# Early loading of the first expert weight tiles on the SP queue, and spacing between the Pool engine's scatter DMAs

A Trainium2 kernel in raw Bass, reviewed for correctness before it was run.

## The reference

~~~python
import numpy as np
import jax
import jax.numpy as jnp
def _softmax(x, axis=-1):
    return jax.nn.softmax(x, axis=axis)
def _gelu(x):
    return jax.nn.gelu(x, approximate=True)
def _silu(x):
    return jax.nn.silu(x)
def _sigmoid(x):
    return jax.nn.sigmoid(x)
def _layernorm(x, axis=-1, eps=1e-05):
    m = jnp.mean(x, axis=axis, keepdims=True)
    v = jnp.var(x, axis=axis, keepdims=True)
    return (x - m) / jnp.sqrt(v + eps)
def _scatter_add(tgt, idx, src, axis=0):
    return tgt.at[idx].add(src)
def _segment_sum(src, seg, n):
    return jax.ops.segment_sum(src, seg, n)
kernel_name = 'mk_flamingo_gated_d1_seqx_r8_3669c9'
def setup_inputs(seed: int=0):
    np.random.seed(seed)
    _w = jnp.asarray
    def _rec_inputs():
        import jax
        import jax.numpy as jnp
        _rk = jax.random.key(seed)
        x = 7.22e-05 + 1 * jax.random.normal(jax.random.fold_in(_rk, 1), (32, 128, 128), jnp.float32)
        _lenS = 128 - jax.random.randint(jax.random.fold_in(_rk, 7), (32,), 0, max(1, 128 // 4) + 1, jnp.int32)
        _lenS2 = 120 - jax.random.randint(jax.random.fold_in(_rk, 8), (32,), 0, max(1, 120 // 4) + 1, jnp.int32)
        _ctx_1024P = jax.random.normal(jax.random.fold_in(_rk, 11), (32, 16, 128), jnp.float32)
        _ctx_1024c = jax.random.dirichlet(jax.random.fold_in(_rk, 511), 0.3 * jnp.ones((16,), jnp.float32), (32, 120))
        _ctx_1024t = jnp.einsum('bsk,bkd->bsd', _ctx_1024c, _ctx_1024P)
        _ctx_1024t = _ctx_1024t * jax.lax.rsqrt(jnp.mean(jnp.square(_ctx_1024t)) + 1e-12) * 0.953939
        ctx_1024 = 4.13588e-05 + 0.999923 * (_ctx_1024t + 0.3 * jax.random.normal(jax.random.fold_in(_rk, 611), (32, 120, 128), jnp.float32))
        _validS = jnp.arange(128)[None, :] < _lenS[:, None]
        _validS2 = jnp.arange(120)[None, :] < _lenS2[:, None]
        _causal = jnp.tril(jnp.ones((128, 128), dtype=bool))
        mask_SxS2_ik0 = jnp.where(jnp.broadcast_to(_validS2[0:1, :], (128, 120)), 0, 1).astype(jnp.int32)
        _g = jax.random.normal(jax.random.fold_in(_rk, 9001), (2, 1), jnp.float32)
        _g = jnp.sign(_g) * jnp.maximum(jnp.abs(_g), 1.0) + (_g == 0) * 1.0
        g_xattn = _g[0]
        g_ffn = _g[1]
        return (x, ctx_1024, mask_SxS2_ik0, g_xattn, g_ffn)
    x, ctx_1024, mask_SxS2_ik0, g_xattn, g_ffn = _rec_inputs()
    def _L0_xattn_setup():
        import jax, jax.numpy as jnp
        import numpy as np
        D_MODEL = 128
        N_HEADS = 16
        D_K = D_MODEL // N_HEADS
        B, L = (4, 256)
        key = jax.random.key(seed)
        ks = jax.random.split(key, 12)
        s_in = 1.0 / np.sqrt(D_MODEL)
        inp = {'Q': jax.random.normal(ks[0], (B, L, D_MODEL), jnp.float32), 'K': jax.random.normal(ks[1], (B, L, D_MODEL), jnp.float32), 'V': jax.random.normal(ks[2], (B, L, D_MODEL), jnp.float32), 'attn_mask': jnp.tril(jnp.ones((L, L), jnp.int32)), 'Wq': jax.random.normal(ks[3], (D_MODEL, D_MODEL), jnp.float32) * s_in, 'bq': jnp.zeros((D_MODEL,), jnp.float32), 'Wk': jax.random.normal(ks[4], (D_MODEL, D_MODEL), jnp.float32) * s_in, 'bk': jnp.zeros((D_MODEL,), jnp.float32), 'Wv': jax.random.normal(ks[5], (D_MODEL, D_MODEL), jnp.float32) * s_in, 'bv': jnp.zeros((D_MODEL,), jnp.float32), 'Wo': jax.random.normal(ks[6], (D_MODEL, D_MODEL), jnp.float32) * s_in, 'bo': jnp.zeros((D_MODEL,), jnp.float32)}
        return inp
    _L0_xattn_all = _L0_xattn_setup()
    _L0_xattn_in = {k: v for k, v in _L0_xattn_all.items() if k in ('Wq', 'bq', 'Wk', 'bk', 'Wv', 'bv', 'Wo', 'bo')}
    del _L0_xattn_all
    def _L0_ffn_setup():
        import jax, jax.numpy as jnp
        import numpy as np
        D_MODEL = 128
        D_FF = 512
        N_EXPERTS = 8
        TOP_K = 2
        S, B = (256, 4)
        key = jax.random.key(seed)
        ks = jax.random.split(key, 7)
        sc_in = 1.0 / np.sqrt(D_MODEL)
        sc_ff = 1.0 / np.sqrt(D_FF)
        return {'x': jax.random.normal(ks[0], (S, B, D_MODEL), dtype=jnp.float32), 'gate_w': jax.random.uniform(ks[1], (D_MODEL, N_EXPERTS), jnp.float32, -sc_in, sc_in), 'gate_b': jnp.zeros((N_EXPERTS,), jnp.float32), 'w1': jax.random.uniform(ks[2], (N_EXPERTS, D_MODEL, D_FF), jnp.float32, -sc_in, sc_in), 'b1': jax.random.uniform(ks[3], (N_EXPERTS, D_FF), jnp.float32, -sc_in, sc_in), 'w2': jax.random.uniform(ks[4], (N_EXPERTS, D_FF, D_MODEL), jnp.float32, -sc_ff, sc_ff), 'b2': jax.random.uniform(ks[5], (N_EXPERTS, D_MODEL), jnp.float32, -sc_ff, sc_ff)}
    _L0_ffn_all = _L0_ffn_setup()
    _L0_ffn_in = {k: v for k, v in _L0_ffn_all.items() if k in ('gate_w', 'gate_b', 'w1', 'b1', 'w2', 'b2')}
    del _L0_ffn_all
    return {'x': x, 'ctx_1024': ctx_1024, 'mask_SxS2_ik0': mask_SxS2_ik0, 'g_xattn': g_xattn, 'g_ffn': g_ffn, 'L0_xattn_Wq': _L0_xattn_in['Wq'], 'L0_xattn_bq': _L0_xattn_in['bq'], 'L0_xattn_Wk': _L0_xattn_in['Wk'], 'L0_xattn_bk': _L0_xattn_in['bk'], 'L0_xattn_Wv': _L0_xattn_in['Wv'], 'L0_xattn_bv': _L0_xattn_in['bv'], 'L0_xattn_Wo': _L0_xattn_in['Wo'], 'L0_xattn_bo': _L0_xattn_in['bo'], 'L0_ffn_gate_w': _L0_ffn_in['gate_w'], 'L0_ffn_gate_b': _L0_ffn_in['gate_b'], 'L0_ffn_w1': _L0_ffn_in['w1'], 'L0_ffn_b1': _L0_ffn_in['b1'], 'L0_ffn_w2': _L0_ffn_in['w2'], 'L0_ffn_b2': _L0_ffn_in['b2']}
def reference(x, ctx_1024, mask_SxS2_ik0, g_xattn, g_ffn, L0_xattn_Wq, L0_xattn_bq, L0_xattn_Wk, L0_xattn_bk, L0_xattn_Wv, L0_xattn_bv, L0_xattn_Wo, L0_xattn_bo, L0_ffn_gate_w, L0_ffn_gate_b, L0_ffn_w1, L0_ffn_b1, L0_ffn_w2, L0_ffn_b2):
    import jax
    import jax.numpy as jnp
    def _L0_xattn_ref(Q, K, V, Wq, bq, Wk, bk, Wv, bv, Wo, bo, attn_mask):
        import jax, jax.numpy as jnp
        import numpy as np
        D_MODEL = 128
        N_HEADS = 16
        D_K = D_MODEL // N_HEADS
        B, L = (4, 256)
        Bq, Lq, D = Q.shape
        Lk = K.shape[1]
        q = (Q @ Wq.T + bq).reshape(Bq, Lq, N_HEADS, D_K).transpose(0, 2, 1, 3)
        k = (K @ Wk.T + bk).reshape(Bq, Lk, N_HEADS, D_K).transpose(0, 2, 1, 3)
        v = (V @ Wv.T + bv).reshape(Bq, Lk, N_HEADS, D_K).transpose(0, 2, 1, 3)
        scores = jnp.einsum('bhqd,bhkd->bhqk', q, k) / jnp.sqrt(jnp.float32(D_K))
        mask = attn_mask[None, None, :, :]
        scores = jnp.where(mask == 0, jnp.float32(-jnp.inf), scores)
        attn = jax.nn.softmax(scores, axis=-1)
        out = jnp.einsum('bhqk,bhkd->bhqd', attn, v)
        out = out.transpose(0, 2, 1, 3).reshape(Bq, Lq, D)
        return out @ Wo.T + bo
    def _L0_ffn_ref(x, gate_w, gate_b, w1, b1, w2, b2):
        import jax, jax.numpy as jnp
        import numpy as np
        D_MODEL = 128
        D_FF = 512
        N_EXPERTS = 8
        TOP_K = 2
        S, B = (256, 4)
        s, b, d = x.shape
        T = s * b
        x_flat = x.reshape(T, d)
        scores = x_flat @ gate_w + gate_b
        topk_vals, topk_idx = jax.lax.top_k(scores, TOP_K)
        topk_probs = jax.nn.softmax(topk_vals, axis=-1)
        tok = jnp.arange(T)[:, None]
        combine_w = jnp.zeros((T, N_EXPERTS), x.dtype).at[tok, topk_idx].add(topk_probs)
        h = jax.nn.relu(jnp.einsum('td,edf->etf', x_flat, w1) + b1[:, None, :])
        y = jnp.einsum('etf,efd->etd', h, w2) + b2[:, None, :]
        out = jnp.einsum('te,etd->td', combine_w, y)
        return out.reshape(s, b, d)
    x = x + jnp.tanh(g_xattn[0]) * _L0_xattn_ref(_layernorm(x, axis=-1), ctx_1024, ctx_1024, L0_xattn_Wq, L0_xattn_bq, L0_xattn_Wk, L0_xattn_bk, L0_xattn_Wv, L0_xattn_bv, L0_xattn_Wo, L0_xattn_bo, mask_SxS2_ik0)
    x = x + jnp.tanh(g_ffn[0]) * _L0_ffn_ref(_layernorm(x, axis=-1), L0_ffn_gate_w, L0_ffn_gate_b, L0_ffn_w1, L0_ffn_b1, L0_ffn_w2, L0_ffn_b2)
    return x
_drawn_inputs = setup_inputs
def setup_inputs(seed=0):
    import zlib
    import numpy as np
    out = dict(_drawn_inputs(seed))
    spreads = {'L0_xattn_bq': (0.0, 0.279),
     'L0_xattn_bk': (0.0, 0.8),
     'L0_xattn_bv': (0.0, 0.1),
     'L0_xattn_bo': (0.0, 0.1),
     'L0_ffn_gate_b': (0.0, 0.1)}
    factors = {'L0_ffn_b1': 4.807, 'L0_ffn_b2': 3.967}
    for name, (base, spread) in spreads.items():
        noise = np.random.default_rng([zlib.crc32(name.encode()), seed]).standard_normal(out[name].shape)
        drawn = base * np.exp(spread * noise) if base else spread * noise
        out[name] = jnp.asarray(drawn.astype(out[name].dtype))
    for name, factor in factors.items():
        out[name] = (out[name] * factor).astype(out[name].dtype)
    return out
~~~

## The kernel before

This version passed the check below.

Parts that the change does not touch are left out, as marked.

~~~python
from contextlib import ExitStack
import concourse.bass as bass
from concourse import mybir
F32 = mybir.dt.float32
F32R = mybir.dt.float32r
I32 = mybir.dt.int32
U32 = mybir.dt.uint32
ALU = mybir.AluOpType
ACT = mybir.ActivationFunctionType
AX_X = mybir.AxisListType.X
B, LQ, D = 32, 128, 128
LK = 120
NH, DK = 16, 8
NE, FF = 8, 512
NC = FF // 128
GB = 4
NG = B // GB
HG = 4
NHG = NH // HG
NP = GB * NHG
TOK = GB * LQ
KEYS = GB * LK
EPS = 1e-5
MASKED = -1e30
NR = GB * NG + 6
EXTRAS = {0: (("V", 0), ("C", 1)), 1: (("K", 1), ("PROJ", -1)),
          2: (("Z", 1), ("Q", 1)), 3: (("Z2", -1), ("GATE", -1))}
FIRST = ("C", "K", "Z", "Q", "V")
SCATTERS = {0: (-3, (3,)), 1: (-2, (0,)), 2: (-2, (1,)), 3: (-2, (2,))}
LAST_SCATTERS = {0: (), 1: (0,), 2: (1,), 3: (2, 3)}
SB = (6, 2)
NB = len(SB)
SB0 = [sum(SB[:b]) for b in range(NB)]
LAST = [SB0[b] + SB[b] for b in range(NB)]
TS = 256
TH = TS // 128
FULL = (2 * SB[0] * TOK - NE * (TS - 1)) // TS
NTB = [FULL, max((2 * NG * TOK + NE * (TS - 1)) // TS - FULL, (2 * SB[1] * TOK + 2 * NE * (TS - 1)) // TS)]
N0 = [sum(NTB[:b]) for b in range(NB + 1)]
NTM = max(NTB)
CAP = NG * TOK
NJ = CAP // TS
ROWS = NE * CAP + NE * TS
W_B1 = FF + NC * D
W_B2 = W_B1 + NC
WROW = W_B2 + D
NW = 4
NZ = 6
ROUTE_1, ROUTE = 4, 17
R_COUNT = 10
R_POS = 13
NTAB = 13
ZW, Z_TOK, Z_EXP = D + 4, D, D + 1
NYO = 10
NDP = NYO + 4
TRASH = 2 + NDP * TS
UB = GB // 2
NU = B // UB
NYG = 6
NPT = 8
ZROW = 8 * ZW
NIT = 48
LEAD = TH + 1
OPENING = ((-2, (0, 1)), (-1, (2,))) if TH == 2 else ((-1, (0, 1)),)
SUBS = [2 * TH * (n + 1) for n in NTB]
CA = NC // TH
PAIRS = 4
DRAIN_PAIRS = {32: 4, 33: 4, 34: 4, 35: 4, 36: 4, 37: 4}
NEVER = 10 ** 6
def round_plan():
    subs, pre, k = {}, {}, 0
    for b in range(NB):
        j, k = 0, max(k, GB * (LAST[b] + 1) + 4)
        if k < NR:
            pre[k] = b
        while j < SUBS[b] and k < NR:
            n = 2 * DRAIN_PAIRS.get(k, PAIRS)
            subs[k] = [(b, i) for i in range(j, min(j + n, SUBS[b]))]
            j, k = j + n, k + 1
    return subs, pre
PLAN, PRE = round_plan()
ROUND_OF = {key: k for k, keys in PLAN.items() for key in keys}
PLANNED = [sum(1 for key in ROUND_OF if key[0] == b) for b in range(NB)]
FIRST_SUB = min(PLAN, default=B)
LAST_U = min(NHG * (FIRST_SUB - 1) + 1, NHG * B - 1)
STEPS = [(b, i) for b in range(NB) for i in [o[0] for o in OPENING] + list(range(SUBS[b] // 2))]
STEP = {key: m for m, key in enumerate(STEPS)}
LATE = B + 1
LATE_ROUND = B
# ... lines 90 to 95 left out
ZT_THROUGH = [sum(1 for key in STEPS[:m + 1] if rows_in(*key)) for m in range(len(STEPS))]
YO_THROUGH = [sum(1 for key in STEPS[:m + 1] if rows_out(key[1]) is not None) for m in range(len(STEPS))]
STEP_OF_ROWS = {(b, q): m for m, (b, i) in enumerate(STEPS) for q in rows_in(b, i)}
# ... lines 99 to 102 left out
LATE_STEP = min(m for m, key in enumerate(STEPS) if step_round(*key) >= LATE_ROUND)
LATE_U = min(TH * N0[b] + i for b in range(NB) for i in range(TH * NTB[b]) if ROUND_OF.get((b, 2 * i), NEVER) >= LATE)
# ... lines 105 to 110 left out
def tile_of(n):
    b = max(b for b in range(NB) if N0[b] <= n)
    return b, n - N0[b]
def rows_of(q):
# ... lines 115 to 120 left out
def sb_of(F):
    return max(b for b in range(NB) if SB0[b] <= F)
def entries_of(k):
    G, p = divmod(k, GB)
    found = []
    for one in EXTRAS[p]:
        F = G + one[1] if one else -1
# ... lines 128 to 141 left out
ENTRY = entry_order()
# ... lines 143 to 145 left out
def at(group, per_group, k):
    return group * per_group + k
def wait(eng, sem, value):
    if value > 0:
        eng.wait_ge(sem, value)
def build(nc, x, ctx, mask, g_x, g_f, wq, bq, wk, bk, wv, bv, wo, bo, gate_w, gate_b, w1, b1, w2, b2,
          ident, sel, iota, hmask, out):
    with ExitStack() as es:
        def sb(name, shape, dt=F32):
            return es.enter_context(nc.sbuf_tensor(name, shape, dt))
        def ps(name):
            return es.enter_context(nc.psum_tensor(name, [128, 512], F32))
        def sem(name):
            return es.enter_context(nc.semaphore(name))
        zs = nc.dram_tensor("zs", [ROWS, ZW], F32, kind="Internal").ap()
        res = nc.dram_tensor("res", [TRASH + 2 * B * LQ, D], F32, kind="Internal").ap()
        wpk = nc.dram_tensor("wpk", [NE, 128, WROW], F32, kind="Internal").ap()
        b2d = nc.dram_tensor("b2d", [NE, D], F32, kind="Internal").ap()
        X = sb("X", [128, B, D])
        ctx_sb = sb("ctx_sb", [LK, B, D])
        I = sb("I", [128, 128])
# ... lines 167 to 216 left out
        Q = sb("Q", [128, 2, TOK])
# ... lines 218 to 222 left out
        P = sb("P", [128, 4, HG, LK])
        PT = sb("PT", [LK, NPT, HG * LQ])
        orec = sb("orec", [128, LQ])
        OT = sb("OT", [128, 2, TOK])
# ... lines 227 to 240 left out
        CU = sb("CU", [128, B + 1, NE], F32R)
# ... lines 242 to 251 left out
        used = sb("used", [128, NE + 1])
        first = sb("first", [128, NB])
        tend = sb("tend", [128, NE, NE])
        end8 = sb("end8", [128, NE])
        icmp = sb("icmp", [128, NTM, NE])
        imul = sb("imul", [128, NTM, NE])
        exf = sb("exf", [128, NB, NTM])
        stf = sb("stf", [128, NTM])
        rowa = sb("rowa", [128, NTM])
        rowt = sb("rowt", [128, NTM])
        tab = sb("tab", [128, NB, 2, NTM], I32)
        wbuf = sb("wbuf", [128, NW, WROW])
        zin = sb("zin", [128, NZ, TH, ZW])
        zT = sb("zT", [128, 2, TS])
        H = sb("H", [128, 2, NC, TS])
        yo = sb("yo", [128, NYO, TH, D])
        dpos = sb("dpos", [128, NDP, TH], U32)
        dsum = sb("dsum", [128, NDP, TH])
        own_i = sb("own_i", [128, NDP * TH], I32)
        own = sb("own", [128, NDP, TH])
        yg = sb("yg", [128, NYG, UB, 2, D])
        spare = sb("spare", [128, 1])
        Sb = [ps(f"S{g}") for g in range(NHG)]
        Tb = ps("T")
        Eb = ps("E")
        Ob = ps("O")
        Ub = ps("U")
        in_first = sem("in_first")
        in_const = sem("in_const")
        in_x = [sem(f"in_x{r}") for r in range(2)]
        in_ctx = [sem(f"in_ctx{r}") for r in range(3)]
        b2t_done = sem("b2t_done")
        b2d_done = sem("b2d_done")
        wpk_done = sem("wpk_done")
        zs_clear = sem("zs_clear")
        out_done = sem("out_done")
        prep_dve = sem("prep_dve")
        prep_pool = sem("prep_pool")
        tanh_done = sem("tanh_done")
        const_done = sem("const_done")
        bvo_ready = sem("bvo_ready")
# ... lines 293 to 312 left out
        route_step = sem("route_step")
        rank_read = sem("rank_read")
        ediff_done = sem("ediff_done")
        pw_step = sem("pw_step")
        table_step = sem("table_step")
        tot_read = sem("tot_read")
        used_step = sem("used_step")
        scat = [sem(f"scat{r}") for r in range(2)]
        w_in = [sem(f"w_in{r}") for r in range(NW)]
        z_in = [sem(f"z_in{r}") for r in range(NZ)]
        zt_done = sem("zt_done")
        u_ready = sem("u_ready")
        h_done = sem("h_done")
        y_ready = sem("y_ready")
        yo_done = sem("yo_done")
        dsum_done = sem("dsum_done")
        y_out = [sem(f"y_out{r}") for r in range(NYO)]
        yg_in = [sem(f"yg_in{r}") for r in range(NYG)]
        comb_first = sem("comb_first")
        weighed = sem("weighed")
        comb_done = sem("comb_done")
        block = es.enter_context(nc.Block())
        N_FIRST = 16 * 8
        N_CONST = 16 * 10
        N_WPK = 16 * (NE + 3)
        X_PARTS = ((GB, 2 * GB), (2 * GB, B))
        C_PARTS = ((0, GB), (GB, 2 * GB), (2 * GB, B))
        def group_x(G):
            return X[:, G * GB:(G + 1) * GB, :]
        def batch_x(G, i):
            return X[:, G * GB + i, :]
        def bank(*key):
            return Sb[ENTRY[key]] if ENTRY[key] < NHG else Eb
        def ranked(eng, F):
            if riding(F):
                eng.wait_ge(rank_read, sum(1 for f in range(F + 1) if riding(f)))
            else:
# ... lines 350 to 365 left out
        def stored(eng, tiles):
            for r in range(NYO):
                wait(eng, y_out[r], 16 * TH * ((tiles - r + NYO - 1) // NYO))
        def unit_x(u):
            return X[:, u * UB:(u + 1) * UB, :]
        @block.sync
        def _(sp):
# ... lines 373 to 386 left out
                c0, c1 = C_PARTS[r + 1]
                sp.dma_start(ctx_sb[:, c0:c1, :], ctx[c0:c1].rearrange("b k d -> k b d")).then_inc(in_ctx[r + 1], 16)
            sp.wait_ge(prep_pool, 4)
            sp.dma_start(zs.rearrange("(p n r) d -> p n (r d)", p=128, r=ZROW // ZW),
                         zero[:].unsqueeze(1).broadcast_to((128, ROWS // 128 * ZW // ZROW, ZROW))).then_inc(zs_clear, 16)
            sp.dma_start(wpk[:, :, 0:FF], w1).then_inc(wpk_done, 16)
            for e in range(NE):
                sp.dma_start(wpk[e, :, FF:W_B1].rearrange("p (c d) -> p c d", c=NC),
                             w2[e].rearrange("(c p) d -> p c d", p=128)).then_inc(wpk_done, 16)
            sp.dma_start(wpk[:, :, W_B1:W_B2].rearrange("e p c -> p e c"),
                         b1.rearrange("p (e c) -> p e c", e=NE)).then_inc(wpk_done, 16)
            sp.wait_ge(b2t_done, 1)
            sp.dma_start(b2d, b2t[:]).then_inc(b2d_done, 16)
            sp.wait_ge(b2d_done, 16)
            sp.dma_start(wpk[:, :, W_B2:WROW].rearrange("e p d -> p e d"),
                         b2d.partition_broadcast(128)).then_inc(wpk_done, 16)
            def load_w(n):
                b, i = tile_of(n)
                wait(sp, yo_done, TH * (n - NW + 1))
                e = sp.value_load(tab[0:1, b, 1, i:i + 1], min_val=0, max_val=NE - 1)
                sp.dma_start(wbuf[:, n % NW, :], wpk[bass.ds(e, 1)].squeeze(0)).then_inc(w_in[n % NW], 16)
            def load_z(n):
                b, i = tile_of(n)
                if i == 0:
                    sp.wait_ge(table_step, NTAB * (b + 1))
                    for q in range(2):
                        sp.wait_ge(scat[q], 16 * 2 * GB * ((LAST[b] + 1 - q) // 2))
                if n >= NZ:
                    c, j = tile_of(n - NZ)
                    sp.wait_ge(zt_done, ZT_THROUGH[STEP_OF_ROWS[c, TH * j + TH - 1]])
                row = sp.value_load(tab[0:1, b, 0, i:i + 1], min_val=0, max_val=ROWS - TS)
                sp.dma_start(zin[:, n % NZ, :, :], zs[bass.ds(row, TS)].rearrange("(h p) d -> p h d", p=128)
                             ).then_inc(z_in[n % NZ], 16)
            def load_results(u):
                if u >= NYG:
                    sp.wait_ge(comb_done, u - NYG + 1)
                sp.dma_start(yg[:, u % NYG, :, :, :].rearrange("p i k d -> p (i k) d"),
                             res[TRASH:].rearrange("(p c) d -> p c d", p=LQ)[:, 2 * UB * u:2 * UB * (u + 1), :]
                             ).then_inc(yg_in[u % NYG], 16)
            def result(u):
                sp.wait_ge(comb_done, u + 1)
                sp.dma_start(out[u * UB:(u + 1) * UB].rearrange("b q d -> q b d"), unit_x(u)).then_inc(out_done, 16)
            sp.wait_ge(wpk_done, N_WPK)
            w_next = z_next = 0
            for b in range(NB):
                for i in range(NTB[b]):
                    known = N0[b + 1]
                    if b + 1 < NB and ROUND_OF.get((b, 2 * TH * (i + 1) - 1), NEVER) > GB * (LAST[b + 1] + 1) + 1:
                        known = N0[b + 2]
                    while z_next < min(N0[b] + i + NZ, known) or w_next < min(N0[b] + i + NW, known):
                        if z_next < min(N0[b] + i + NZ, known):
                            load_z(z_next)
                            z_next += 1
                        if w_next < min(N0[b] + i + NW, known):
                            load_w(w_next)
                            w_next += 1
            stored(sp, N0[NB])
            for u in range(NU):
                load_results(u)
                if u >= NYG - 1:
                    result(u - NYG + 1)
            for u in range(NU - NYG + 1, NU):
                result(u)
            sp.wait_ge(out_done, 16 * NU)
        @block.tensor
        def _(pe):
# ... lines 453 to 469 left out
            def k_entry(G):
                a = entry("K", G)
                freed(pe, "C", G)
                mm(a[:, 0:KEYS], wk_sb[:].rearrange("p g r -> p (g r)"), cT[:], start=True, stop=True).then_inc(e_ready, 1)
            def q_entry(G):
                a = entry("Q", G)
                freed(pe, "Z", G)
                mm(a[:], wq_sb[:].rearrange("p g r -> p (g r)"), z1T[:], start=True, stop=True).then_inc(e_ready, 1)
            def v_entry(G):
                a = entry("V", G)
                freed(pe, "C", G)
                for i in range(GB):
                    last = mm(a[0:LK, i * D:(i + 1) * D], cT[:, i * LK:(i + 1) * LK], wv_sb[:], start=True, stop=True)
                last.then_inc(e_ready, 1)
            def add_mask(n):
# ... lines 485 to 488 left out
                mm(Sb[n % NHG][:, 0:HG * LK].rearrange("p (j k) -> p j k", j=HG), I_r[:],
                   mb_r[:].unsqueeze(1).broadcast_to((128, HG, LK)), start=True, stop=False)
            def scores(k):
                G, i = divmod(k, GB)
# ... lines 493 to 495 left out
                for g in range(NHG):
                    r = slice(32 * g, 32 * g + 32)
                    mm(Sb[g][:, 0:HG * LK].rearrange("p (j k) -> p j k", j=HG), Q[r, G % 2, i * LQ:(i + 1) * LQ],
                       Kb[r, G % 2, :, i * LK:(i + 1) * LK], start=False, stop=True,
                       tile_position=(32 * g, 0)).then_inc(s_ready, 1)
            def transposes(n):
# ... lines 502 to 507 left out
            def steps_read():
                if begun["step"] is not None:
                    wait(pe, yo_done, YO_THROUGH[begun["step"]])
                    wait(pe, zt_done, ZT_THROUGH[begun["step"]])
            def values(k):
                G, i = divmod(k, GB)
# ... lines 514 to 524 left out
            def sums(k):
# ... lines 526 to 532 left out
                F = rank_with(k)
# ... lines 534 to 536 left out
            def proj_entry(G):
                a = entry("PROJ", G)
                pe.wait_ge(o_free, at(G, GB, GB) + 1)
                for i in range(GB):
                    last = mm(a[:, i * D:(i + 1) * D], OT[:, G % 2, i * LQ:(i + 1) * LQ], wo_sb[:], start=True, stop=True)
                last.then_inc(e_ready, 1)
            def z2_entry(F):
# ... lines 544 to 548 left out
            def gate_entry(F):
                a = entry("GATE", F)
                freed(pe, "Z2", F)
                for i in range(GB):
                    last = mm(a[:, i * NE:(i + 1) * NE], z2T[:, i * LQ:(i + 1) * LQ], wg_sb[:], start=True, stop=True)
                last.then_inc(e_ready, 1)
            def ranks(F, a):
                c0 = F * GB
                pe.wait_ge(route_step, at(F, ROUTE, R_COUNT))
                mm(a[:, 0:GB * NE], tri[:], Mh[:].rearrange("p i e -> p (i e)"), start=True, stop=False)
                last = mm(a[:, 0:GB * NE], ones[:], CU[:, c0:c0 + GB, :].rearrange("p i e -> p (i e)"), start=False,
                          stop=True)
                if F + 1 in LAST:
                    last = mm(a[:, GB * NE:(GB + 1) * NE], ones[:], CU[:, c0 + GB, :], start=True, stop=True)
                return last
            def rank_entry(F):
# ... lines 565 to 568 left out
            def first_product(b, i):
                n, a = N0[b] + i // TH, TH * N0[b] + i
                pe.wait_ge(w_in[n % NW], 16 * (n // NW + 1))
                pe.wait_ge(zt_done, ZT_THROUGH[STEP_OF_ROWS[b, TH * (i // TH) + TH - 1]])
                before = prior(a, late_u)
# ... lines 574 to 579 left out
                for c in range(CA):
                    h = i % TH * CA + c
                    last = mm(u_bank(a)[:, c * TS:(c + 1) * TS], wbuf[:, n % NW, h * 128:(h + 1) * 128],
                              zT[:, n % 2, :], start=True, stop=True)
                last.then_inc(u_ready, 1)
            def y_step(b, i):
# ... lines 586 to 588 left out
                if before is not None:
                    wait(pe, yo_done, YO_THROUGH[before])
                    wait(pe, zt_done, ZT_THROUGH[before])
                if m == LATE_STEP:
                    pe.wait_ge(s_free, NHG * B)
# ... lines 594 to 597 left out
                if q is not None:
                    n, h = N0[b] + q // TH, q % TH
                    pe.wait_ge(h_done, NC * (n + 1))
                    for c in range(NC):
                        last = mm(y[:, 2 * 128:3 * 128], H[:, n % 2, c, h * 128:(h + 1) * 128],
                                  wbuf[:, n % NW, FF + c * D:FF + (c + 1) * D], start=(c == 0), stop=(c == NC - 1))
                for q in rows_in(b, i):
                    n, h = N0[b] + q // TH, q % TH
# ... lines 606 to 646 left out
            pe.wait_ge(prep_dve, 13)
            mm(Ob[:, 0:D], bvb[:], wo_sb[:], start=True, stop=True).then_inc(bvo_ready, 1)
            for n in range(NHG):
                add_mask(n)
# ... lines 651 to 653 left out
            for k in range(NR):
                round_(k)
            for b in range(NB):
                if PLANNED[b] == 0:
                    for i, _ in OPENING:
                        y_step(b, i)
                for j in range(PLANNED[b], SUBS[b]):
                    pair([(b, j)])
        @block.scalar
        def _(act):
            def exps(n):
                act.wait_ge(max_done, n + 1)
                wait(act, t_ready, n - 3)
                a = Sb[n % NHG]
                for j in range(HG):
# ... lines 669 to 671 left out
            def copy_pt(n):
                act.wait_ge(t_ready, n + 1)
                wait(act, pv_done, n // NHG - 1)
                nc.scalar.copy(PT[:, n % NPT, :], t_bank(n)[0:LK, :]).then_inc(pt_act, 1)
            def evict(name, G):
# ... lines 677 to 684 left out
                elif name == "K":
                    ready(act, *key)
                    wait(act, kb_done, G)
                    nc.scalar.activation(Kt[:], a[:, 0:KEYS], ACT.Identity, bias=bkn[:, 0:1]).then_inc(e_free, 1)
                elif name == "Z2":
# ... lines 690 to 694 left out
            def hidden(b, i):
# ... lines 696 to 700 left out
                for c in range(CA):
                    h = i % TH * CA + c
                    nc.scalar.activation(H[:, n % 2, h, :], u_bank(a)[:, c * TS:(c + 1) * TS], ACT.Relu,
                                         bias=wbuf[:, n % NW, W_B1 + h:W_B1 + h + 1]).then_inc(h_done, 1)
            def pair(keys):
                for b, j in keys:
# ... lines 707 to 745 left out
            for k in range(NR):
                round_(k)
            for b in range(NB):
                for j in range(PLANNED[b], SUBS[b]):
                    pair([(b, j)])
            for u in range(NU):
# ... lines 752 to 756 left out
                ins.then_inc(weighed, 1)
        @block.gpsimd
        def _(pool):
            def rstd(mv, r, done, G):
                nc.gpsimd.tensor_tensor(r[:, 0, :], mv[:, :, 1], eps4[:], ALU.add).then_inc(done, 1)
                pool.wait_ge(done, at(G, 2, 1))
                nc.gpsimd.tensor_tensor(r[:, 1, :], r[:, 0, :], mhalf4[:], ALU.pow).then_inc(done, 1)
            def normalise(dst, G, mv, r, done, r_done):
                pool.wait_ge(r_done, at(G, 2, 2))
                for i in range(GB):
                    ins = nc.gpsimd.tensor_scalar(dst[:, i, :], batch_x(G, i), mv[:, i, 0:1], r[:, 1, i:i + 1],
                                                  ALU.subtract, ALU.mult)
                ins.then_inc(done, 1)
            def masked_keys(G):
                freed(pool, "K", G)
                if G >= 2:
                    pool.wait_ge(s_ready, NP * (G - 1))
                for j in range(HG):
                    ins = nc.gpsimd.tensor_scalar(Kb[:, G % 2, j, :], Kt[:], hm[:, j:j + 1], None, ALU.mult)
                ins.then_inc(kb_done, 1)
            def residual_base(G):
                if G >= 1:
                    freed(pool, "PROJ", G - 1)
                nc.gpsimd.tensor_tensor(xb[:], group_x(G), bo_sb[:].unsqueeze(1).broadcast_to((128, GB, D)),
                                        ALU.add).then_inc(xb_done, 1)
            def behind_sums(k):
                if 1 <= k <= B:
                    pool.wait_ge(pv_done, k)
            def scatter(F, part, parts):
                if part == 0:
                    if F == 0:
                        pool.wait_ge(zs_clear, 16)
                    pool.wait_ge(z2_done, F + 1)
                    pool.wait_ge(route_step, at(F, ROUTE, R_POS))
                for i in range(GB):
                    for k in range(2):
                        if (2 * i + k) * parts // (2 * GB) != part:
                            continue
                        nc.gpsimd.indirect_dma_start(
                            out=zs, out_offset=bass.IndirectOffsetOnAxis(ap=posu[:, F, k, i:i + 1], axis=0),
                            in_=z2[:, F % 2, i, :], in_offset=None).then_inc(scat[F % 2], 16)
            def scatter_out(b, i):
                q = rows_out(i)
                if q is None:
                    return
                n, h = N0[b] + q // TH, q % TH
                pool.wait_ge(yo_done, TH * N0[b] + q + 1)
                nc.gpsimd.indirect_dma_start(
                    out=res, out_offset=bass.IndirectOffsetOnAxis(ap=dpos[:, n % NDP, h:h + 1], axis=0),
                    in_=yo[:, n % NYO, h, :], in_offset=None).then_inc(y_out[n % NYO], 16)
            def round_(k):
                G, p = divmod(k, GB)
                F, parts = SCATTERS[p]
                if p == 2 and 0 <= G - 1 < NG:
                    pool.wait_ge(ln2_step, at(G - 1, 2, 2))
                    rstd(mv2, rstd2, rstd2_done, G - 1)
                    if G >= 3:
                        pool.wait_ge(scat[(G - 1) % 2], 16 * 2 * GB * ((G - 1) // 2))
                    normalise(z2[:, (G - 1) % 2, :, 0:D], G - 1, mv2, rstd2, z2_done, rstd2_done)
                if 0 <= G + F < NG and G + F + 1 not in LAST:
                    for part in parts:
                        behind_sums(k)
                        scatter(G + F, part, GB)
                if G - 1 in LAST:
                    for part in LAST_SCATTERS[p] if G < NG else range(GB) if p == 1 else ():
                        behind_sums(k)
                        scatter(G - 2, part, GB)
                if p == 2 and G + 1 < NG:
                    masked_keys(G + 1)
                if p == 3 and G + 2 < NG:
                    pool.wait_ge(ln1_step, at(G + 2, 2, 2))
                    rstd(mv1, rstd1, rstd1_done, G + 2)
                    ready(pool, "Z", G + 1)
                    normalise(z1, G + 2, mv1, rstd1, z1_done, rstd1_done)
                if p == 3 and G < NG:
                    residual_base(G)
                for b, j in PLAN.get(k, []):
                    if j % 2:
                        scatter_out(b, j // 2)
            nc.gpsimd.memset(eps4[:], EPS)
            nc.gpsimd.memset(mhalf4[:], -0.5)
            nc.gpsimd.iota(it_i[:], pattern=[[1, NIT]], base=0, channel_multiplier=0).then_inc(prep_pool, 1)
            nc.gpsimd.iota(tri_i[:], pattern=[[1, 128]], base=0, channel_multiplier=-1).then_inc(prep_pool, 1)
            nc.gpsimd.iota(tok_i[:], pattern=[[2, B]], base=TRASH, channel_multiplier=2 * B)
            nc.gpsimd.iota(own_i[:], pattern=[[128, NDP * TH]], base=2, channel_multiplier=1).then_inc(prep_pool, 1)
            nc.gpsimd.memset(zero[:], 0.0).then_inc(prep_pool, 1)
            nc.gpsimd.memset(CU[:, 0, :].bitcast(F32), 0.0)
            nc.gpsimd.memset(z2[:, :, :, D:ZW], 0.0)
            nc.gpsimd.memset(oneV[:], 0.0).then_inc(const_done, 1)
            pool.wait_ge(const_done, 1)
            for g in range(NHG):
                nc.gpsimd.memset(oneV[:, g, DK * g:DK * g + DK], 1.0)
            nc.gpsimd.memset(Vm[:], 0.0).then_inc(const_done, 1)
            pool.wait_ge(const_done, 2)
            for G in range(2):
                pool.wait_ge(ln1_step, at(G, 2, 2))
                rstd(mv1, rstd1, rstd1_done, G)
                if G == 0:
                    normalise(z1, 0, mv1, rstd1, z1_done, rstd1_done)
                    masked_keys(0)
                else:
                    ready(pool, "Z", 0)
                    normalise(z1, 1, mv1, rstd1, z1_done, rstd1_done)
            pool.wait_ge(prep_dve, 16)
            pool.wait_ge(o_free, 1)
            for k in range(NR):
                round_(k)
            for b in range(NB):
                for j in range(PLANNED[b], SUBS[b]):
                    if j % 2:
                        scatter_out(b, j // 2)
        @block.vector
        def _(dve):
            v = nc.vector
            def apart():
                v.memset(spare[0:1, :], 0.0)
            def stats(stat, mv, G, step):
                for i in range(GB):
                    ins = v.bn_stats(stat[:, i, :], batch_x(G, i))
                ins.then_inc(step, 1)
                dve.wait_ge(step, at(G, 2, 1))
                apart()
                for i in range(GB):
                    ins = v.bn_aggr(mv[:, i, :], stat[:, i, :])
                ins.then_inc(step, 1)
            def values_in(G):
                if G == 0:
                    freed(dve, "Q", 0)
                ready(dve, "V", G)
# ... lines 886 to 889 left out
            def row_max(n):
# ... lines 891 to 893 left out
                v.tensor_reduce(nmax[:, n % 4, :], Sb[n % NHG][:, 0:HG * LK].rearrange("p (j k) -> p j k", j=HG),
                                AX_X, ALU.max, negate=True).then_inc(max_done, 1)
            def copy_pt(n):
                dve.wait_ge(t_ready, n + 1)
                wait(dve, pv_done, n // NHG - 1)
                v.tensor_copy(PT[:, n % NPT, :], t_bank(n)[0:LK, :]).then_inc(pt_dve, 1)
            def slots(F, a):
# ... lines 901 to 906 left out
            def unload(k):
# ... lines 908 to 910 left out
                F = rank_with(k)
# ... lines 912 to 917 left out
            def residual(G):
                ready(dve, "PROJ", G)
                dve.wait_ge(xb_done, G + 1)
                v.tensor_tensor(group_x(G), bank("PROJ", G)[:].rearrange("p (i d) -> p i d", i=GB), xb[:],
                                ALU.add).then_inc(e_free, 1)
            def route(F, part):
                count = [(0, 0, ROUTE_1, R_COUNT, R_COUNT, R_POS)[part]]
                def then(ins, needed=True):
                    count[0] += 1
                    ins.then_inc(route_step, 1)
                    if needed:
                        dve.wait_ge(route_step, at(F, ROUTE, count[0]))
                if part == 0:
                    ready(dve, "GATE", F)
                    v.tensor_tensor(gs[:], bank("GATE", F)[:, 0:GB * NE].rearrange("p (i e) -> p i e", i=GB),
                                    bg_sb[:].unsqueeze(1).broadcast_to((128, GB, NE)),
                                    ALU.add).then_inc(e_free, 1)
                elif part == 1:
                    freed(dve, "GATE", F)
                    apart()
# ... lines 938 to 943 left out
                    then(ins)
                    then(v.tensor_tensor(diff[:], top[:, :, 1], top[:, :, 0], ALU.subtract), False)
                    then(v.tensor_copy(idxf[:], idx[:, :, 0:2]))
                    assert count[0] == ROUTE_1
                elif part == 2:
                    dve.wait_ge(route_step, at(F, ROUTE, ROUTE_1))
                    c0 = F * GB
# ... lines 951 to 958 left out
                    assert count[0] == R_COUNT
                elif part == 3:
                    ready(dve, "RANK", F)
                    slots(F, bank("RANK", F)).then_inc(e_free, 1)
                elif part == 4:
                    ranked(dve, F)
                    then(v.tensor_tensor(pm[:], hot[:, F, :, :, :], pe8[:].unsqueeze(1).broadcast_to((128, 2, GB, NE)), ALU.mult))
# ... lines 966 to 968 left out
                    v.tensor_copy(z2[:, F % 2, :, Z_EXP], idxf[:, :, 0])
                    then(v.tensor_copy(posu[:, F, :, :], posf[:, F, :, :]), False)
                    assert count[0] == R_POS
                else:
# ... lines 973 to 975 left out
                    then(v.tensor_scalar(pw[:, F, 0, :], prec[:], tf[:, 0:1], None, ALU.mult))
                    then(v.tensor_tensor(pw[:, F, 1, :], pw[:, F, 0, :], ediff[:], ALU.mult), False)
                    assert count[0] == ROUTE
            def table(b, part):
                NT = NTB[b]
                count = [(0, 5, 9)[part]]
                def then(ins, needed=True):
                    count[0] += 1
                    ins.then_inc(table_step, 1)
                    if needed:
                        dve.wait_ge(table_step, NTAB * b + count[0])
                if part == 0:
                    ranked(dve, LAST[b] - 1)
                    v.tensor_tensor(tcmp[:], jt[:].unsqueeze(1).broadcast_to((128, NE, NJ)),
# ... lines 990 to 992 left out
                    then(v.tensor_reduce(all8[:], tcmp[:], AX_X, ALU.add))
                    then(v.tensor_tensor(nt8[:], all8[:], used[:, 0:NE], ALU.subtract), False)
                    then(v.tensor_tensor(g8[:], all8[:], used[:, 1:NE + 1], ALU.subtract))
                    then(v.tensor_tensor(tend[:], upto[:], nt8[:].unsqueeze(1).broadcast_to((128, NE, NE)), ALU.mult))
                    then(v.tensor_reduce(end8[:], tend[:], AX_X, ALU.add))
                    assert count[0] == 5
                elif part == 1:
                    then(v.tensor_tensor(icmp[:, 0:NT, :], end8[:].unsqueeze(1).broadcast_to((128, NT, NE)),
                                         it[:, 0:NT].unsqueeze(2).broadcast_to((128, NT, NE)), ALU.is_le))
                    then(v.tensor_tensor(imul[:, 0:NT, :], icmp[:, 0:NT, :], g8[:].unsqueeze(1).broadcast_to((128, NT, NE)),
                                         ALU.mult), False)
                    then(v.tensor_reduce(exf[:, b, 0:NT], icmp[:, 0:NT, :], AX_X, ALU.add))
                    then(v.tensor_reduce(stf[:, 0:NT], imul[:, 0:NT, :], AX_X, ALU.add))
                    assert count[0] == 9
                else:
# ... lines 1008 to 1011 left out
                    then(v.tensor_scalar(tab[:, b, 0, 0:NT], rowt[:, 0:NT], float(TS), float(ROWS - TS), ALU.mult, ALU.min),
                         False)
                    then(v.tensor_tensor(st8[:], end8[:], nt8[:], ALU.subtract))
                    assert count[0] == NTAB
                    if b == 0:
                        v.tensor_scalar(left8[:], st8[:], -1.0, float(FULL), ALU.mult, ALU.add).then_inc(used_step, 1)
# ... lines 1018 to 1022 left out
            def y_step(b, i):
# ... lines 1024 to 1027 left out
                if rows:
# ... lines 1029 to 1032 left out
                    if h == TH - 1:
                        dve.wait_ge(dsum_done, n + 1)
                        v.tensor_tensor(dpos[:, n % NDP, :], dsum[:, n % NDP, :], own[:, n % NDP, :], ALU.max)
                    wait(dve, u_ready, TH * (n - 1))
                    if len(rows) == 2 and TH == 2:
                        ins = v.tensor_copy(zT[:, n % 2, :], y[:, 2 * 128:4 * 128])
# ... lines 1039 to 1044 left out
                if q is not None:
                    n, h = N0[b] + q // TH, q % TH
                    wait(dve, y_out[n % NYO], 16 * TH * (n // NYO))
                    v.tensor_tensor(yo[:, n % NYO, h, :], y[:, 2 * 128:3 * 128], wbuf[:, n % NW, W_B2:WROW],
                                    ALU.add).then_inc(yo_done, 1)
            def step(keys):
# ... lines 1051 to 1115 left out
            done = [0]
            def made(ins, needed=True):
                done[0] += 1
                ins.then_inc(prep_dve, 1)
# ... lines 1120 to 1171 left out
def kernel(x, ctx_1024, mask_SxS2_ik0, g_xattn, g_ffn, L0_xattn_Wq, L0_xattn_bq, L0_xattn_Wk, L0_xattn_bk,
# ... lines 1173 to 1203 left out
    for name, v in arrays.items():
        named[f"in_{name}"] = v
        args.append(nc.dram_tensor(f"in_{name}", v.shape, mybir.dt.from_np(v.dtype), kind="ExternalInput").ap())
    out = nc.dram_tensor("out_0", (B, LQ, D), F32, kind="ExternalOutput").ap()
# ... lines 1208 to 1211 left out
~~~

## The change

The first `NW` expert weight tiles depend only on the tile table, so the SP queue now loads them as soon as the table is ready, before it waits for the token scatters that the `zin` loads need. `load_w` gets its own wait on the table for the first tile of each super-block. The Pool engine also fills a scratch tile after each late scatter DMA, so that its descriptors are spread out and the weight and token loads can get in between. The spacing is left off before round `B` for the token scatters, and for the last few output scatters.

~~~diff
--- before.py
+++ after.py
@@ -270,8 +270,9 @@
         own_i = sb("own_i", [128, NDP * TH], I32)
         own = sb("own", [128, NDP, TH])
         yg = sb("yg", [128, NYG, UB, 2, D])
         spare = sb("spare", [128, 1])
+        idle = sb("idle", [128, 370])
         Sb = [ps(f"S{g}") for g in range(NHG)]
         Tb = ps("T")
         Eb = ps("E")
         Ob = ps("O")
@@ -327,8 +328,9 @@
         yo_done = sem("yo_done")
         dsum_done = sem("dsum_done")
         y_out = [sem(f"y_out{r}") for r in range(NYO)]
         yg_in = [sem(f"yg_in{r}") for r in range(NYG)]
+        paused = sem("paused")
         comb_first = sem("comb_first")
         weighed = sem("weighed")
         comb_done = sem("comb_done")
         block = es.enter_context(nc.Block())
@@ -401,8 +403,10 @@
             sp.dma_start(wpk[:, :, W_B2:WROW].rearrange("e p d -> p e d"),
                          b2d.partition_broadcast(128)).then_inc(wpk_done, 16)
             def load_w(n):
                 b, i = tile_of(n)
+                if i == 0:
+                    sp.wait_ge(table_step, NTAB * (b + 1))
                 wait(sp, yo_done, TH * (n - NW + 1))
                 e = sp.value_load(tab[0:1, b, 1, i:i + 1], min_val=0, max_val=NE - 1)
                 sp.dma_start(wbuf[:, n % NW, :], wpk[bass.ds(e, 1)].squeeze(0)).then_inc(w_in[n % NW], 16)
             def load_z(n):
@@ -427,8 +431,11 @@
                 sp.wait_ge(comb_done, u + 1)
                 sp.dma_start(out[u * UB:(u + 1) * UB].rearrange("b q d -> q b d"), unit_x(u)).then_inc(out_done, 16)
             sp.wait_ge(wpk_done, N_WPK)
             w_next = z_next = 0
+            while w_next < NW:
+                load_w(w_next)
+                w_next += 1
             for b in range(NB):
                 for i in range(NTB[b]):
                     known = N0[b + 1]
                     if b + 1 < NB and ROUND_OF.get((b, 2 * TH * (i + 1) - 1), NEVER) > GB * (LAST[b + 1] + 1) + 1:
@@ -778,12 +785,17 @@
                 if G >= 1:
                     freed(pool, "PROJ", G - 1)
                 nc.gpsimd.tensor_tensor(xb[:], group_x(G), bo_sb[:].unsqueeze(1).broadcast_to((128, GB, D)),
                                         ALU.add).then_inc(xb_done, 1)
+            spaces = [0]
+            def pause():
+                wait(pool, paused, spaces[0])
+                nc.gpsimd.memset(idle[:], 0.0).then_inc(paused, 1)
+                spaces[0] += 1
             def behind_sums(k):
                 if 1 <= k <= B:
                     pool.wait_ge(pv_done, k)
-            def scatter(F, part, parts):
+            def scatter(F, part, parts, spaced=False):
                 if part == 0:
                     if F == 0:
                         pool.wait_ge(zs_clear, 16)
                     pool.wait_ge(z2_done, F + 1)
@@ -794,17 +806,21 @@
                             continue
                         nc.gpsimd.indirect_dma_start(
                             out=zs, out_offset=bass.IndirectOffsetOnAxis(ap=posu[:, F, k, i:i + 1], axis=0),
                             in_=z2[:, F % 2, i, :], in_offset=None).then_inc(scat[F % 2], 16)
-            def scatter_out(b, i):
+                        if spaced:
+                            pause()
+            def scatter_out(b, i, spaced):
                 q = rows_out(i)
                 if q is None:
                     return
                 n, h = N0[b] + q // TH, q % TH
                 pool.wait_ge(yo_done, TH * N0[b] + q + 1)
                 nc.gpsimd.indirect_dma_start(
                     out=res, out_offset=bass.IndirectOffsetOnAxis(ap=dpos[:, n % NDP, h:h + 1], axis=0),
                     in_=yo[:, n % NYO, h, :], in_offset=None).then_inc(y_out[n % NYO], 16)
+                if spaced:
+                    pause()
             def round_(k):
                 G, p = divmod(k, GB)
                 F, parts = SCATTERS[p]
                 if p == 2 and 0 <= G - 1 < NG:
@@ -815,13 +831,13 @@
                     normalise(z2[:, (G - 1) % 2, :, 0:D], G - 1, mv2, rstd2, z2_done, rstd2_done)
                 if 0 <= G + F < NG and G + F + 1 not in LAST:
                     for part in parts:
                         behind_sums(k)
-                        scatter(G + F, part, GB)
+                        scatter(G + F, part, GB, k >= B)
                 if G - 1 in LAST:
                     for part in LAST_SCATTERS[p] if G < NG else range(GB) if p == 1 else ():
                         behind_sums(k)
-                        scatter(G - 2, part, GB)
+                        scatter(G - 2, part, GB, k >= B)
                 if p == 2 and G + 1 < NG:
                     masked_keys(G + 1)
                 if p == 3 and G + 2 < NG:
                     pool.wait_ge(ln1_step, at(G + 2, 2, 2))
@@ -831,9 +847,9 @@
                 if p == 3 and G < NG:
                     residual_base(G)
                 for b, j in PLAN.get(k, []):
                     if j % 2:
-                        scatter_out(b, j // 2)
+                        scatter_out(b, j // 2, True)
             nc.gpsimd.memset(eps4[:], EPS)
             nc.gpsimd.memset(mhalf4[:], -0.5)
             nc.gpsimd.iota(it_i[:], pattern=[[1, NIT]], base=0, channel_multiplier=0).then_inc(prep_pool, 1)
             nc.gpsimd.iota(tri_i[:], pattern=[[1, 128]], base=0, channel_multiplier=-1).then_inc(prep_pool, 1)
@@ -863,9 +879,9 @@
                 round_(k)
             for b in range(NB):
                 for j in range(PLANNED[b], SUBS[b]):
                     if j % 2:
-                        scatter_out(b, j // 2)
+                        scatter_out(b, j // 2, b + 1 < NB or j < SUBS[b] - 8 * TH)
         @block.vector
         def _(dve):
             v = nc.vector
             def apart():
~~~

## The check

The check is the build for the chip, then a run in the instruction-level simulator with its race detector on. The run must end, and the outputs must be finite and agree with the reference within bounds. The ways it can end:

A. it passes
B. a data race: two accesses to the same memory (SBUF, PSUM or DRAM) that nothing orders, a PSUM bank conflict among them
C. a semaphore race: a wait that different increments can meet, or an increment or clear that is not ordered with a wait and can change what the wait sees
D. deadlock or hang: instructions wait on each other for ever, whether the build finds the cycle, the simulator stops, or the run times out
E. NaN or inf turns up in an output or on the way
F. wrong values: finite, but they differ from the reference by more than the check allows
G. a read of memory that was never written or still holds another tile's data, or an access out of bounds
H. the build refuses the kernel: no space, an operand or instruction that the hardware rules do not allow, or a check of the builder such as low-precision accumulation
I. the chip stops the program with an error

## The review, before the run

The constants come first. `NTB` is [16, 23], `N0` is [0, 16, 39], `SUBS` is [68, 96], `NR` is 38 and `PLANNED` is [48, 0].

**Expert table read by the early weight loads.** DVE writes `tab[:, b, 1, :]` and SP reads it through `sp.value_load(tab[0:1, b, 1, i:i + 1], ...)`. Before the change the order came from `load_z(0)`, which ran first and waited for `table_step`. `load_w(0)` now runs first, but it carries `sp.wait_ge(table_step, NTAB * (b + 1))`, which is 13. That is the same value that covered this read before, and `table` asserts `count[0] == NTAB` at its end. Tiles 1 to 3 follow on the same queue. Tile 16 waits for 26, and at i = 12 `load_z(16)` has already made that wait.

**`wpk`.** `sp.wait_ge(wpk_done, N_WPK)` still stands ahead of the new loop. It asks for 16·11, and the eleven DMAs are w1, eight of w2, b1 and b2. Safe.

**`wbuf` slots.** For n = 0..3 the wait is `TH * (n - NW + 1)`, at most 0, so these are first uses of four separate slots with four separate `w_in` semaphores. The main loop then starts with `w_next` = 4. At i = 0 it issues only z0..z5. At i = 1 it issues z6 and w4, and w4 waits for `yo_done` 2, as before. No tile is loaded twice or skipped. `NW` is below `NTB[0]`, so the new loop never reaches tile 16.

**Deadlock on SP.** The old queue stopped at `table_step` 13 and then at `scat`. The new one stops at `table_step` 13, issues four loads with no further wait, then stops at `scat`. The table depends on ranks and on DVE, and not on anything SP issues between those points. The order around i = 12, where `load_z(16)` waits for all eight groups, is unchanged. Pool issues group 7's scatters in round 37 ahead of that round's `scatter_out` calls.

**`paused` and `idle`.** Only Pool writes `idle` and nobody reads it. `wait(pool, paused, spaces[0])` waits for n after n memsets have been issued, and the first wait is for 0 and is skipped. Each wait can be met only by the preceding memset's increment, so the rewrites are ordered and Pool cannot block on itself. Groups 6 and 7 give 16 pauses, the first super-block's outputs 32, and the second at most 40. The value stays below 100.

**Signatures.** `scatter_out` gained a required argument, and both call sites, in `round_` and in the tail, pass it. `k >= B` is evaluated in `round_`, where `k` is the round, so the inner `k in range(2)` does not disturb it.

**Scatter buffers in flight.** `z2` is rewritten only after `pool.wait_ge(scat[(G - 1) % 2], ...)`. That wait also keeps group 6's increments from filling the count for groups 0, 2 and 4. `yo` reuse waits for `y_out[n % NYO]`. A `dpos` slot, and the trash rows it names, come back after 14 tiles. DVE has by then waited for the scatter of the slot's old tile, at the `yo` write ten tiles after it. These orders are semaphores, not timing, so a slower Pool cannot break them.

**Operand rules and numerics.** A Pool fp32 `memset` of an SBUF tile with `then_inc` is already used for `zero`. No arithmetic or index changes.

**Space.** This place deserves the least trust. `idle` adds 1480 bytes per partition. The declarations in view add up to about 127.8 KB: `wbuf` 18496, `X`, `ctx_sb` and `PT` 16384 each, `yg` 12288, `yo` 10240. The hidden ones include `Kb` at 15360 bytes, `zero` and `z2` at 4224 each, the value and normalisation tiles, and constants. A rough total is 180 to 200 KB. The Trainium skill's SBUF page leaves about 208 KiB after the descriptor scratch, so 1.5 KB should fit, but the hidden declarations prevent a proof. One more semaphore brings the total to somewhere near 90.

Chances: A 0.84, B 0.03, C 0.01, D 0.03, E 0.005, F 0.01, G 0.01, H 0.06, I 0.005.

Forecast: A

## The result

The version passed the check. It also gave the right result on a Trainium2 chip.

## An earlier try

An earlier version of this change failed with a data race:

~~~text
RaceCondition: Single-core race (core 0)
WRITE(idle) without proper synchronization with prior op WRITE(idle) which is Pool instruction #200, but this WRITE is only synchronized with Pool instructions through #191.
Prior Instruction I-6969 :  PL Memset out=[dt.float32@idle_set:[[370, 128], [1, 370]]] mode=Const constant=0 
Current Instruction I-6974 :  PL Memset out=[dt.float32@idle_set:[[370, 128], [1, 370]]] mode=Const constant=0 
~~~

From that version to this one:

~~~diff
--- before.py
+++ after.py
@@ -323,18 +323,19 @@
         z_in = [sem(f"z_in{r}") for r in range(NZ)]
         zt_done = sem("zt_done")
         u_ready = sem("u_ready")
         h_done = sem("h_done")
         y_ready = sem("y_ready")
         yo_done = sem("yo_done")
         dsum_done = sem("dsum_done")
         y_out = [sem(f"y_out{r}") for r in range(NYO)]
         yg_in = [sem(f"yg_in{r}") for r in range(NYG)]
+        paused = sem("paused")
         comb_first = sem("comb_first")
         weighed = sem("weighed")
         comb_done = sem("comb_done")
         block = es.enter_context(nc.Block())
         N_FIRST = 16 * 8
         N_CONST = 16 * 10
         N_WPK = 16 * (NE + 3)
         X_PARTS = ((GB, 2 * GB), (2 * GB, B))
         C_PARTS = ((0, GB), (GB, 2 * GB), (2 * GB, B))
@@ -779,20 +780,23 @@
                     pool.wait_ge(s_ready, NP * (G - 1))
                 for j in range(HG):
                     ins = nc.gpsimd.tensor_scalar(Kb[:, G % 2, j, :], Kt[:], hm[:, j:j + 1], None, ALU.mult)
                 ins.then_inc(kb_done, 1)
             def residual_base(G):
                 if G >= 1:
                     freed(pool, "PROJ", G - 1)
                 nc.gpsimd.tensor_tensor(xb[:], group_x(G), bo_sb[:].unsqueeze(1).broadcast_to((128, GB, D)),
                                         ALU.add).then_inc(xb_done, 1)
+            spaces = [0]
             def pause():
-                nc.gpsimd.memset(idle[:], 0.0)
+                wait(pool, paused, spaces[0])
+                nc.gpsimd.memset(idle[:], 0.0).then_inc(paused, 1)
+                spaces[0] += 1
             def behind_sums(k):
                 if 1 <= k <= B:
                     pool.wait_ge(pv_done, k)
             def scatter(F, part, parts, spaced=False):
                 if part == 0:
                     if F == 0:
                         pool.wait_ge(zs_clear, 16)
                     pool.wait_ge(z2_done, F + 1)
                     pool.wait_ge(route_step, at(F, ROUTE, R_POS))
~~~

## Which parts matter

Each of these was run through the same check:

- the change without its part at lines 405 to 431 (from `wait(sp, yo_done, TH * (n - NW + 1))`) of the kernel before: passed the check

## Why

The change has two independent parts. SP loads the first `NW` = 4 weight tiles earlier, and Pool adds a scratch `memset` after some scatters.

**`idle` is written many times by one engine.** This place decides the outcome. The helper is

`wait(pool, paused, spaces[0])`
`nc.gpsimd.memset(idle[:], 0.0).then_inc(paused, 1)`
`spaces[0] += 1`

Before the memset with count n, Pool waits until n earlier memsets have completed. Exactly n have been issued by then and only Pool increments `paused`, so no other increment can meet the wait. The first wait is for 0, and `wait` emits nothing for it. The memset waited for always stands earlier in Pool's own queue, so Pool cannot block on itself.

The small slip here was made in the earlier try. It had only `nc.gpsimd.memset(idle[:], 0.0)`, and the check stopped with `WRITE(idle) without proper synchronization with prior op WRITE(idle)`. The second memset was ordered only through Pool instruction #191, while the first was #200. Program order on one engine did not count as ordering, even though nothing reads `idle` and every write stores zero. The shown difference between that version and this one is the `paused` semaphore alone, so the wait and increment are what removed the race.

**The table before the early weight loads.** The new loop `while w_next < NW:` runs before any `load_z`, and `load_z(0)` used to be what waited for the table. `load_w` reads `tab[0:1, b, 1, i:i + 1]`, so it now carries `sp.wait_ge(table_step, NTAB * (b + 1))`. For tile 0 that is 13, the count that `table` checks with `assert count[0] == NTAB`. Tiles 1 to 3 follow on the same queue. Moving the loop without that wait would leave SP's read unordered against DVE's writes; not run.

**Slots and counts.** For n = 0 to 3 the value `TH * (n - NW + 1)` is at most 0, so the four loads fill four fresh slots with four separate `w_in` semaphores. `w_next` stands at 4 when the main loop begins. That loop therefore issues z0 to z5 at i = 0, then z6 and w4 at i = 1.

A bound one larger would be dangerous. SP would wait in `load_w(4)` for `yo_done` 2, while `load_z(0)`, whose rows those outputs need, stands later in the same SP queue. That would be a deadlock; not run.

**Buffers behind the delayed scatters.** The pauses delay Pool but add no buffer to the scatter path. Pool's `normalise` still rewrites its columns of `z2` only after `pool.wait_ge(scat[(G - 1) % 2], ...)`, and `yo` only after `wait(dve, y_out[n % NYO], 16 * TH * (n // NYO))`. These are counted waits, so a slower Pool only makes the waiters wait longer.

**Space.** `idle` takes 370 × 4 = 1480 bytes per partition. The build accepted it.

The run without the SP part also passed, so the Pool pauses stand without the early loads. That part covers both SP insertions, the table wait and the loop together, so the run does not show what the loop does without its wait. The SP part without the pauses was not run. No timing is shown, so whether either part makes the kernel faster is not settled.

## On a chip

The result states that this version also gave the right result on a Trainium2 chip, so the numbers are covered there for that run. Whether the pauses really spread the scatter descriptors on hardware, and what they cost, rests on nothing shown.

## The review in hindsight

The forecast was right, and its deciding step holds: "Each wait can be met only by the preceding memset's increment, so the rewrites are ordered and Pool cannot block on itself." The earlier try confirms that this was the point to check, since the same memset without `paused` failed as a data race.

The step on the table is also sound. It noticed that `load_z(0)` used to supply the ordering and that `load_w` now makes the wait itself with the same value. The trace of tile 16, where `load_z(16)` at i = 12 precedes `load_w(16)`, agrees with the visible constants.

The ranking of risk was reasonable for the code in view, where `pause()` already had its wait. The review named SBUF space as the place of least trust and gave H the largest failing chance. Its space estimate could not be closed, because many declarations are left out. The place where the earlier try had failed was `pause()`: one buffer rewritten by one engine dozens of times, which the check rejected until the counted wait on `paused` was added. The review treats it correctly but does not say that without that wait it would be a race.

## What to carry to other kernels

A scratch write added only for delay is still a write: when it repeats on one buffer off TensorE, check that each one is ordered by a wait or an explicit drain after the completion of the one before, even on the same engine and even if nobody reads it. The race detector rejected the bare version and accepted the version with a counted semaphore. When a load is moved ahead of another on a queue, list the waits that the other made for it and check that the moved load now makes each of them itself or stands behind an instruction on its queue that does.
